# A change to a kernel

A Trainium2 kernel in raw Bass. Each change is traced through the code before it is run; then its result is given, and at the end why.

## The inputs

From the reference program:

~~~python
kernel_name = 'mk_vit_tower_cls_d2_tok_img1024_r4_761f64'
~~~

The reference program's inputs, by name, type and shape:

~~~text
x: float32 [16, 3, 96, 96]
cls_tok: float32 [1, 1, 256]
L0_tok_Wp: float32 [768, 256]
L0_tok_bp: float32 [256]
L0_tok_ln1_g: float32 [768]
L0_tok_ln1_b: float32 [768]
L0_tok_ln2_g: float32 [256]
L0_tok_ln2_b: float32 [256]
L0_attn_Wq: float32 [256, 256]
L0_attn_bq: float32 [256]
L0_attn_Wk: float32 [256, 256]
L0_attn_bk: float32 [256]
L0_attn_Wv: float32 [256, 256]
L0_attn_bv: float32 [256]
L0_attn_Wo: float32 [256, 256]
L0_attn_bo: float32 [256]
L0_ffn_centroids: float32 [8, 256]
L0_ffn_ln_g: float32 [8, 256]
L0_ffn_ln_b: float32 [8, 256]
L0_ffn_w1: float32 [8, 1024, 256]
L0_ffn_b1: float32 [8, 1024]
L0_ffn_w2: float32 [8, 256, 1024]
L0_ffn_b2: float32 [8, 256]
L1_attn_w_q: float32 [256, 256]
L1_attn_w_k: float32 [256, 256]
L1_attn_w_v: float32 [256, 256]
L1_attn_w_o: float32 [256, 256]
L1_ffn_router_w: float32 [256, 8]
L1_ffn_router_b: float32 [8]
L1_ffn_w1: float32 [8, 256, 2048]
L1_ffn_w2: float32 [8, 1024, 256]
~~~

## The kernel

This version passes the check below. Parts that the changes do not touch are left out, as marked.

~~~python
from contextlib import ExitStack
import numpy as np
import concourse.bass as bass
from concourse import mybir
P = 128
IMAGES, CHANNELS, SIDE, PATCH = 16, 3, 96, 16
GRID = SIDE // PATCH
SEQ = GRID * GRID + 1
TOKENS = IMAGES * SEQ
TILES = -(-TOKENS // P)
ROWS = TILES * P
D = 256
DC = D // P
PD = PATCH * PATCH * CHANNELS
PC = PD // P
HEADS, HD = 16, 16
PAIRS = IMAGES // 2
PW = 2 * SEQ
# ... lines 19 to 33 left out
SCALE = HD ** -0.5
# ... lines 35 to 43 left out
def constant_columns():
    p = np.arange(P)[:, None]
    token = np.arange(ROWS).reshape(TILES, P).T
    inv_freq = 1.0 / 10000.0 ** (np.arange(0, HD, 2, dtype=np.float32) / HD)
    angle = np.outer(np.arange(SEQ, dtype=np.float32), inv_freq.astype(np.float32))
    freq = (np.arange(P) % HD) // 2
    sign = np.where(np.arange(P) % 2 == 0, -1.0, 1.0)[:, None]
    q = np.arange(P) % QPAD
    causal = np.where(np.arange(SEQ)[None, :] > q[:, None], NEG, 0.0)
    valid = (token < TOKENS)
    image = np.where(valid, token // SEQ, -1)
    is_patch = valid & (token % SEQ != 0)
    flat = np.arange(ROWS)
    own_block = np.append(np.arange(EXPERTS - 1), LAST_BLOCK)
    tables = {
        "ident": np.eye(P),
        "minus_half": np.full((P, TILES), -0.5),
        "cos": np.cos(angle).T[freq],
# ... lines 62 to 67 stand in the diff
        "pad_slot": np.where(valid, 0, DUMP + token - TOKENS),
        "earlier": np.triu(np.ones((P, P)), 1),
        "ones": np.ones((P, P)),
        "first": (valid[:, :, None] * (EXPERTS - np.arange(EXPERTS))).reshape(P, -1),
        "full": np.broadcast_to(WIN * np.arange(1, 1 + SPILLS), (P, SPILLS)),
        "own_window": np.broadcast_to(WIN * own_block - 1, (P, EXPERTS)),
        "to_spill": np.broadcast_to(WIN * (STATIC - own_block), (P, EXPERTS)),
        "last_slot": WIN * LAST_BLOCK + p,
        "upto": np.broadcast_to(np.tril(np.ones((EXPERTS, EXPERTS))).reshape(-1), (P, EXPERTS * EXPERTS)),
# ... lines 77 to 84 stand in the diff
    for name, table in tables.items():
        where[name] = (at, at + table.shape[1])
        at += table.shape[1]
    join = lambda ts: np.concatenate([np.asarray(t, np.float32) for t in ts.values()], 1)
    return join(tables), join(row_tables), where
CONST, CONST_ROWS, CONST_AT = constant_columns()
CONST_FIRST = P + TILES
def vit_tower(nc, xp, cls_ln2b, Wp, ln1, bp, ln2_g, const, const_rows, wa0, ba0, wo0, bo0, cent, w1_0, w2_0, par_0, b2_0,
              wa1, router, router_b, w1_1, w2_1, out):
    with ExitStack() as ctx:
        def sb(name, shape, dt=F32):
            return ctx.enter_context(nc.sbuf_tensor(name, shape, dt))
        def sem(name):
            return ctx.enter_context(nc.semaphore(name))
        slots_in = nc.dram_tensor("slots_in", [SLOTS, D], F32)
        slots_out = nc.dram_tensor("slots_out", [SLOTS, D], F32)
        slot_row = nc.dram_tensor("slot_row", [P, TILES], F32)
        cst = sb("cst", [P, CONST.shape[1]])
        def table(name, rows=P):
# ... lines 104 to 110 stand in the diff
        earlier_b = sb("earlier_b", [P, P], BF16)
        ones_b = sb("ones_b", [P, P], BF16)
        arena = sb("arena", [P, RING0 * SLOT0])
        late = arena[:, EARLY0 * SLOT0:]
        patches = late[:, 0:TILES * PD].rearrange("p (t d) -> p t d", d=PD)
        wide = late[:, TILES * PD:TILES * PD + IMAGES * D]
        rest = late[:, TILES * PD + IMAGES * D:]
        patchT = wide[:, 0:PC * ROWS].rearrange("p (c n) -> p c n", n=ROWS)
        vD = wide[0:PW].rearrange("p (i d) -> p i d", d=D)
        wp_s = sb("wp_s", [P, PC, D])
# ... lines 121 to 138 left out
        vT = xd_z[:].rearrange("p a t d -> p (a t d)")[:, 0:DC * IMAGES * 2 * SEQ].rearrange(
            "p (c i o k) -> p c i o k", c=DC, i=IMAGES, o=2)
        xT = sb("xT", [P, DC, ROWS])
        oT = sb("oT", [P, DC, ROWS])
        xqb = sb("xqb", [P, TILES, D], BF16)
        xTb = sb("xTb", [P, DC, ROWS], BF16)
# ... lines 145 to 162 left out
        invT = sb("invT", [P, ROWS])
        wsum = sb("wsum", [P, 4])
        wmean = sb("wmean", [P, 4])
        wscale = sb("wscale", [P, 4])
        qk_scale = sb("qk_scale", [P, 1])
        qr, kr = (patches[:].rearrange("p t d -> p (t d)")[:, i * DC * ROWS:(i + 1) * DC * ROWS].rearrange("p (c n) -> p c n", n=ROWS)
                  for i in range(2))
        qW = sb("qW", [P, 2, DC, 2, QPAD])
        pT = rest[0:PW, 0:2 * 8 * P].rearrange("p (b g n) -> p b g n", b=2, g=8)
        vM = rest[0:PW, 2 * 8 * P:2 * 8 * P + 4 * D].rearrange("p (b j d) -> p b j d", b=2, j=2)
        kM = rest[:, 2 * 8 * P + 4 * D:2 * 8 * P + 4 * D + 16 * DC * SEQ].rearrange("p (b c j a k) -> p b c j a k", b=2, c=DC, j=2, a=4)
        sc = sb("sc", [P, 2, 2, 8 * SEQ])
# ... lines 175 to 181 stand in the diff
        gate = sb("gate", [P, TILES])
        r1 = sb("r1", [P, TILES, EXPERTS + 1])
        rsmall = sb("rsmall", [P, TILES])
        hot = sb("hot", [P, TILES + 1, EXPERTS], BF16)
        rank = sb("rank", [P, TILES, EXPERTS])
        cmp = sb("cmp", [P, 2 * TILES * IMAGES])
        nwin = sb("nwin", [P, EXPERTS])
        wend = sb("wend", [P, EXPERTS])
        wbeg = sb("wbeg", [P, EXPERTS])
        winexp = sb("winexp", [P, SPILLS + 3])
# ... lines 192 to 210 left out
        slot_of_token = sc[:].rearrange("p b r n -> p (b r n)")[:, 0:ROWS]
        psum = ctx.enter_context(nc.psum_tensor("psum", [P, 8, 512], F32))
        block = None
        S = {}
        def s(name):
            if name not in S:
                S[name] = sem(name)
            return S[name]
# ... lines 219 to 240 left out
        def loads(sp):
# ... lines 242 to 248 left out
            for dst, src in ((bp_s, bp), (ln2g_s, ln2_g)):
                sp.dma_start(dst[:], src.rearrange("(a d) -> a d", a=1).to_broadcast([P, D])).then_inc(s("in_rows"), 16)
            sp.dma_start(cls_s[:], cls_ln2b[:]).then_inc(s("in_rows"), 16)
            sp.dma_start(cst[:, CONST_FIRST:], const[:, CONST_FIRST:]).then_inc(s("in_const"), 16)
            sp.dma_start(cst_rows[:], const_rows[:]).then_inc(s("in_const"), 16)
# ... lines 254 to 289 left out
        def rows_vector(layer):
            kind, dst = (1, xd) if layer == 0 else (0, x)
            for i in range(ON_SCALAR, TILES):
                nc.vector.tensor_scalar(dst[:, i, :], h[:, i, :], mv[:, i, 0:1], rstd_both[:, kind, i:i + 1],
                                        ALU.subtract, ALU.mult).then_inc(s("rows_normed"), 1)
        def rows_scalar(act, layer):
            kind, dst = (1, xd) if layer == 0 else (0, x)
            act.wait_ge(s("shift_ready"), 1 + 2 * layer)
            for i in range(ON_SCALAR):
                nc.scalar.activation(dst[:, i, :], h[:, i, :], ACT.Identity, bias=shift_both[:, kind, i:i + 1],
# ... lines 300 to 306 left out
        def embed_vector(dve, do):
            nc.vector.memset(zero[:], 0.0).then_inc(s("zeros"), 1)
            do(nc.vector.memset(oT[:], 0.0))
# ... lines 310 to 328 left out
            for stage, i in EMBED_STAGES:
# ... lines 330 to 348 left out
                elif stage == "h":
# ... lines 350 to 352 left out
                    do(nc.vector.tensor_tensor(rstd_of("y", i), rstd_of("y", i), table("is_patch")[:, i:i + 1], ALU.mult))
# ... lines 354 to 370 left out
        def embed_gpsimd(pool):
            pool.wait_ge(s("in_first"), 16)
            for n, (kind, i) in enumerate(EMBED_POWERS):
                k = POWERS_OF[kind]
                pool.wait_ge(s("veps_ready"), n + 1)
                nc.gpsimd.tensor_tensor(rstd3[:, k, i:i + 1], veps3[:, k, i:i + 1], table("minus_half")[:, 0:1],
                                        ALU.pow).then_inc(s("rstd_ready"), 1)
        def two_banks(c):
            b = 2 * (c % 2)
            return psum[:, b:b + 2, :].rearrange("p b n -> p (b n)")[:, 0:ROWS]
# ... lines 381 to 385 left out
        def embed_scalar(act, do):
            act.wait_ge(s("in_embed"), 32)
            for c in range(PC):
                nc.scalar.activation(wpg_s[:, c, :], wp_s[:, c, :], ACT.Copy, scale=ln1_s[:, 0, c:c + 1]).then_inc(s("wpg_ready"), 1)
            for i in range(TILES):
                act.wait_ge(s("patchT_ps"), i + 1)
                nc.scalar.activation(patchT[:, :, i * P:(i + 1) * P], patch_banks(i).rearrange("p (c n) -> p c n", n=P),
                                     ACT.Copy).then_inc(s("patchT"), 1)
                if i == 0:
                    act.wait_ge(s("in_first"), 16)
                    nc.scalar.activation(identb[:], ident, ACT.Copy)
            act.wait_ge(s("in_const"), 32)
            nc.scalar.activation(earlier_b[:], table("earlier"), ACT.Copy)
            nc.scalar.activation(ones_b[:], table("ones"), ACT.Copy)
            nc.scalar.activation(causal_b[:], table("causal"), ACT.Copy).then_inc(s("identb_ready"), 1)
# ... lines 401 to 403 left out
        def turn_embedded_tensor(pe, i):
            pe.wait_ge(s("x_normed"), i + 1)
            for c in range(DC):
                last = nc.tensor.transpose(bank(turned_bank(i))[:, c * P:(c + 1) * P], x[:, i, c * P:(c + 1) * P], ident)
            last.then_inc(s("turned_ps"), 1)
        def turn_embedded_scalar(act, i):
            act.wait_ge(s("turned_ps"), i + 1)
            nc.scalar.activation(xT[:, :, i * P:(i + 1) * P], bank(turned_bank(i))[:, 0:DC * P].rearrange("p (c n) -> p c n", n=P),
                                 ACT.Copy).then_inc(s("turned"), 1)
        def embed_tensor(pe):
# ... lines 414 to 430 left out
            def row_constants(i):
                if i >= 2:
                    pe.wait_ge(s("h_made"), i - 1)
                nc.tensor.matmul(psum[:, 6 + i % 2, 0:D], patch_row[:, i * P:(i + 1) * P], cls_s[:],
# ... lines 435 to 469 left out
        def turn_scalar(act, dst, turned):
            for i in range(TILES):
                act.wait_ge(s("turned_ps"), turned * TILES + i + 1)
                nc.scalar.activation(dst[:, :, i * P:(i + 1) * P], psum[:, i, 0:DC * P].rearrange("p (c n) -> p c n", n=P),
                                     ACT.Copy).then_inc(s("turned"), 1)
        swapped = patches[:].rearrange("p t d -> p (t d)")[:, 2 * DC * ROWS:2 * DC * ROWS + 4 * HALF].rearrange("p (s n) -> p s n", n=HALF)
        def bank(b, parts=P):
            return psum[0:parts, b, :]
        def keep_warm(pe, b, count):
            for _ in range(count):
                nc.tensor.matmul(bank(b)[:, 0:8 * SEQ], identb[:], causal_b[:], start=True, stop=True)
        def attention(layer):
            done = layer * PAIRS
            read = layer * (PAIRS + 2) + 2
# ... lines 484 to 491 left out
            by_key = [("t", p) for p in range(PAIRS)]
# ... lines 493 to 504 left out
            def project_tensor(pe, first=0, end=len(units)):
                for n in range(first, end):
# ... lines 507 to 521 left out
                    if unit[0] == "t":
                        p = unit[1]
                        pe.wait_ge(s("v_read" + L), DC * (p // (PAIRS // 2) + 1))
                        for j in range(2):
                            for c in range(DC):
                                last = nc.tensor.transpose(
                                    unit_psum(n, PW)[:, j * D + c * P:j * D + (c + 1) * P],
# ... lines 529 to 535 left out
            def values_twice(c, half):
                return vT[:, c, half * IMAGES // 2:(half + 1) * IMAGES // 2, :, :]
            def twice(tokens):
                return tokens.rearrange("p (i o k) -> p i o k", o=1, k=SEQ).to_broadcast([P, IMAGES // 2, 2, SEQ])
# ... lines 540 to 550 left out
            def rotate_vector(dve, half):
                images = lambda a: a.rearrange("p (i k) -> p i k", k=SEQ)
                over_images = lambda name: table(name).rearrange("p (o k) -> p o k", o=1).to_broadcast([P, IMAGES // 2, SEQ])
# ... lines 554 to 578 left out
            def project_scalar(act):
                for n, unit in enumerate(units):
# ... lines 581 to 591 left out
                        nc.scalar.activation(rotated_part(turns.index(unit)), unit_psum(n)[:, 0:HALF], ACT.Identity,
                                             bias=ba0_s[:, g, c:c + 1]).then_inc(s("qk_read" + L), 1)
                    if unit[0] == "t":
                        p = unit[1]
                        act.wait_ge(s("unit" + L), n + 1)
                        nc.scalar.activation(vD[:, 2 * p:2 * p + 2, :], unit_psum(n, PW).rearrange("p (j d) -> p j d", d=D),
                                             ACT.Copy).then_inc(s("t_read" + L), 1)
            def scores_psum(buf):
                return psum[:, 2 * buf:2 * buf + 2, 0:8 * SEQ]
            def scores_tensor(pe, p, buf):
# ... lines 602 to 608 stand in the diff
                        rows = slice(64 * j, 64 * j + QPAD)
                        for r in range(2):
                            if layer == 0:
                                block = slice(64 * r, 64 * r + QPAD)
                                nc.tensor.matmul(bank(2 * buf + r)[rows, columns], identb[block, block], causal_b[block, columns],
                                                 start=True, stop=False)
                            last = nc.tensor.matmul(bank(2 * buf + r)[rows, columns], qW[64 * r:64 * r + 64, buf, c, j, :],
                                                    kM[64 * r:64 * r + 64, buf, c, j, :, :].rearrange("p a k -> p (a k)"),
                                                    start=(layer == 1), stop=True)
                last.then_inc(s("sc_ps"), 1)
            def early(p):
                return isinstance(p, int) and p < 2
            def turn_probs_tensor(pe, p, buf):
                pe.wait_ge(s("exp"), done + p + 1)
                if not (isinstance(p, int) and p == 0):
                    pe.wait_ge(s("pT_ready"), done + p)
                for g in range(8):
                    last = nc.tensor.transpose(bank(4 + g // 4, PW)[:, (g % 4) * P:(g % 4 + 1) * P],
                                               prob[:, buf, 2 * g:2 * g + 2, :].rearrange("p a k -> p (a k)"), ident)
                last.then_inc(s("pT_ps"), 1)
            def output_tensor(pe, p, buf):
                pe.wait_ge(s("pT_ready"), done + p + 1)
                pe.wait_ge(s("vM_ready"), done + p + 1)
                dst = bank(6 + buf)
                for g in range(8):
                    r, c, hp = g // 4, (g // 2) % 2, g % 2
                    row = 64 * r + 32 * hp
                    for j in range(2):
# ... lines 637 to 646 stand in the diff
                    project_tensor(pe, 0, LATE + 2)
                    pe.wait_ge(s("t_read" + L), PAIRS)
                    scores_tensor(pe, 0, 0)
                    project_tensor(pe, LATE + 2)
                    scores_tensor(pe, 1, 1)
                else:
                    project_tensor(pe)
                for kind in ("qk", "t", "v"):
                    pe.wait_ge(s(f"{kind}_read" + L), read_count(len(units), kind))
                if layer == 1:
                    keep_warm(pe, 6, 8)
                    scores_tensor(pe, 0, 0)
# ... lines 659 to 668 stand in the diff
                    pe.wait_ge(s("o_read"), read + min(PAIRS, -(-(i + 1) * P // PW)))
                    if i == TILES - 1:
                        pe.wait_ge(s("pT_ready"), done + PAIRS)
                    for c in range(DC):
                        if layer == 0:
                            last = nc.tensor.matmul(tile_bank(i), oT[:, c, i * P:(i + 1) * P], wo0_s[:, c, :], start=(c == 0), stop=(c == DC - 1))
                        else:
                            last = nc.tensor.transpose(tile_bank(i)[:, c * P:(c + 1) * P], oT[:, c, i * P:(i + 1) * P], ident)
# ... lines 677 to 685 stand in the diff
                finish(3)
                keep_warm(pe, 5, 4)
                finish(4)
            def softmax_vector(dve, p, buf):
                heads = lambda a: a.rearrange("p r (n k) -> p r n k", k=SEQ)
                dve.wait_ge(s("sc_ps"), done + p + 1)
                nc.vector.reduce_max(smax[:, buf], heads(scores_psum(buf)), AX.X).then_inc(s("smax"), 1)
                dve.wait_ge(s("smax"), done + p + 1)
                if not early(p):
                    dve.wait_ge(s("exp"), done + p - 1)
# ... lines 696 to 714 stand in the diff
                    residual_bias_vector(dve, do)
                else:
# ... lines 717 to 731 stand in the diff
                if not early(p):
                    pool.wait_ge(s("sc_ps"), done + p - 1)
                pair = lambda a: a[:, :, bass.ds(p * PW, PW)].rearrange("p c (j k) -> p c j k", k=SEQ)
                nc.gpsimd.tensor_copy(qW[:, buf, :, :, 0:SEQ], pair(qr))
                for c in range(DC):
                    last = nc.gpsimd.tensor_tensor(
                        kM[:, buf, c, :, :, :],
                        kr[:, c, bass.ds(p * PW, PW)].rearrange("p (j o k) -> p j o k", o=1, k=SEQ).to_broadcast([P, 2, 4, SEQ]),
                        table("head4").rearrange("p (o a u) -> p o a u", o=1, u=1).to_broadcast([P, 2, 4, SEQ]), ALU.mult)
                last.then_inc(s("kM_ready"), 1)
            def gpsimd(pool):
# ... lines 743 to 747 left out
                if layer == 0:
                    add_gpsimd(pool, 1)
                pool.wait_ge(s("rotated") if layer == 0 else s("qk_read" + L), len(turns))
                with pool.Fori(2, PAIRS // 2) as u:
                    for b in range(2):
                        spread_gpsimd(pool, u * 2 + b, b)
            def mask_values_scalar(act, p, buf):
                act.wait_ge(s("o_read"), read + p - 1)
                of_heads = lambda a, odd: a.rearrange("p j (n a d) -> p (j n) a d", a=2, d=HD)[:, :, odd, :]
                for odd in range(2):
# ... lines 758 to 763 stand in the diff
                    if not early(p):
                        act.wait_ge(s("pT_ps"), done + p - 1)
                    nc.scalar.activation(prob[:, buf].rearrange("p n k -> p (n k)"), sc[:, buf].rearrange("p r n -> p (r n)"), ACT.Exp,
                                         scale=SCALE if layer == 0 else qk_scale[:, 0:1]).then_inc(s("exp"), 1)
                    if not (isinstance(p, int) and p == 0):
# ... lines 769 to 777 stand in the diff
                act.wait_ge(s("t_read" + L), PAIRS)
                step(0, 0)
                step(1, 1)
                with act.Fori(1, PAIRS // 2 - 1) as u:
                    for b in range(2):
# ... lines 783 to 788 stand in the diff
        def moe(layer):
            L = f"_m{layer}"
            F1 = FF * (1 + layer)
            w1, w2 = (w1_0, w2_0) if layer == 0 else (w1_1, w2_1)
            logit_w = cent_s if layer == 0 else router_s
            HC = F1 // P
            SLOT, EARLY, RING = (SLOT0, EARLY0, RING0) if layer == 0 else (SLOT1, EARLY1, RING1)
            LOOPED, EXTRA, LAST = STATIC % RING, EXPERTS % RING, (EXPERTS - 1) % RING
            def w1_slot(slot):
                return arena[:, slot * SLOT:slot * SLOT + DC * F1]
# ... lines 799 to 808 left out
            def tail_windows(engine, body):
                engine.wait_ge(s("table"), 1 + layer)
                count, pairs = load_count(engine), load_pairs(engine)
                with engine.Fori(0, pairs) as u:
# ... lines 813 to 816 left out
            def logits_tensor(pe):
                def logits(i):
                    pe.wait_ge(s("turned"), (1 + layer) * TILES + i + 1)
                    for c in range(DC):
                        last = nc.tensor.matmul(bank(7)[:, i * EXPERTS:(i + 1) * EXPERTS], xT[:, c, i * P:(i + 1) * P],
# ... lines 822 to 829 left out
                keep_warm(pe, 6, 8)
                pe.wait_ge(s("hot"), 1 + layer)
                ranks = bank(5)[:, 0:(TILES + 1) * EXPERTS]
# ... lines 833 to 837 left out
                keep_warm(pe, 4, 4)
            def route_vector(dve, do):
# ... lines 840 to 845 left out
                logits = bank(7)[:, 0:TILES * EXPERTS].rearrange("p (t e) -> p t e", e=EXPERTS)
# ... lines 847 to 857 left out
                do(nc.vector.tensor_tensor(mark, mark, table("first").rearrange("p (t e) -> p t e", e=EXPERTS), ALU.mult))
# ... lines 859 to 869 left out
                ranks = bank(5)[:, 0:TILES * EXPERTS].rearrange("p (t e) -> p t e", e=EXPERTS)
                do(nc.vector.scalar_tensor_tensor(out=rank[:], in0=ranks, scalar=1.0, in1=picked, op0=ALU.add, op1=ALU.mult))
                for b in range(2):
                    for i in range(TILES):
                        nc.vector.tensor_scalar(chosen[:, i, b * WIN:(b + 1) * WIN], table("slot"), rank[:, i, b:b + 1], None,
                                                ALU.is_equal).then_inc(s("chosen"), 1)
                counts = bank(5)[:, TILES * EXPERTS:(TILES + 1) * EXPERTS]
                c5 = cmp[:, 0:EXPERTS * SPILLS].rearrange("p (e t) -> p e t", t=SPILLS)
                placed = do.post(nc.vector.tensor_tensor(mark, rank[:], per_expert(table("own_window")), ALU.add))
                do(nc.vector.tensor_tensor(c5, counts.rearrange("p (e o) -> p e o", o=1).to_broadcast([P, EXPERTS, SPILLS]),
                                           table("full").rearrange("p (o t) -> p o t", o=1).to_broadcast([P, EXPERTS, SPILLS]), ALU.is_gt))
                do(nc.vector.reduce_sum(nwin[:], c5, AX.X))
                c8 = cmp[:, EXPERTS * SPILLS:EXPERTS * (SPILLS + EXPERTS)].rearrange("p (e f) -> p e f", f=EXPERTS)
                do(nc.vector.tensor_tensor(c8, table("upto").rearrange("p (e f) -> p e f", f=EXPERTS),
# ... lines 884 to 886 left out
                do(nc.vector.scalar_tensor_tensor(out=wbeg[:], in0=wbeg[:], scalar=float(WIN), in1=table("to_spill"), op0=ALU.mult, op1=ALU.add))
# ... lines 888 to 893 left out
                do(nc.vector.tensor_tensor(slot_f[:], slot_f[:], table("pad_slot"), ALU.add))
                nc.vector.tensor_copy(slot_i[:], slot_f[:]).then_inc(s("slots"), 1)
            def tables_vector(dve, do):
                cw = cmp[:, 0:(SPILLS + 2) * EXPERTS].rearrange("p (w e) -> p w e", e=EXPERTS)
                do(nc.vector.tensor_tensor(cw, wend[:].rearrange("p (o e) -> p o e", o=1).to_broadcast([P, SPILLS + 2, EXPERTS]),
                                           table("window").rearrange("p (w o) -> p w o", o=1).to_broadcast([P, SPILLS + 2, EXPERTS]), ALU.is_le))
# ... lines 900 to 912 left out
                dve.sem_inc(s("table"), 1)
# ... lines 914 to 919 left out
                do(nc.vector.reciprocal(gate[:], gate[:]))
# ... lines 921 to 932 left out
            def dispatch_gpsimd(pool):
# ... lines 934 to 937 left out
                for i in range(TILES):
                    pool.indirect_dma_start(out=slots_in[:, :], out_offset=bass.IndirectOffsetOnAxis(ap=slot_i[:, i:i + 1], axis=0),
                                            in_=rows[:, i, :], in_offset=None).then_inc(s("dispatched" + L), 16)
                def store(w, u, b):
                    pool.wait_ge(s("z_ready" + L), w + 1)
                    pool.dma_start(slots_out[bass.ds(w * WIN, WIN), :], zw[:, b, :]).then_inc(s(f"z_stored{b}" + L), 16)
# ... lines 944 to 949 left out
                nc.gpsimd.tensor_tensor(stored[:], table("ones")[0:1, 0:1], table("ones")[0:1, 0:1], ALU.mult).then_inc(s("all_stored"), 1)
                pool.wait_ge(s("all_stored"), layer + 1)
                for i in range(TILES):
                    pool.indirect_dma_start(out=z[:, i, :], out_offset=None, in_=slots_out[:, :],
                                            in_offset=bass.IndirectOffsetOnAxis(ap=slot_gi[:, i:i + 1], axis=0)).then_inc(s(f"z_back{i}"), 16)
            def load_weights(sp, e, slot):
                for dst, src in ((w1_slot(slot), w1), (w2_slot(slot), w2)):
                    sp.dma_start(dst, src[bass.ds(e, 1), :, :].rearrange("e p n -> (e p) n")).then_inc(s(f"w_in{slot}" + L), 16)
# ... lines 958 to 964 left out
            def load_b2(sp, e, b):
                if layer == 0:
                    sp.dma_start(b2_s[:, b, :], b2_0[bass.ds(e, 1), :].to_broadcast([P, D])).then_inc(s(f"b2_in{b}"), 16)
            def weights_sync(sp):
                sp.wait_ge(s("o_ps"), (1 + layer) * PAIRS)
# ... lines 970 to 976 left out
                sp.dma_start(slot_of_token, slot_row.rearrange("p t -> (p t)").rearrange("(a n) -> a n", a=1).to_broadcast([P, ROWS])).then_inc(s("row_in"), 16)
# ... lines 978 to 989 left out
                def load(w, u, b, slot, spilt):
                    e = sp.value_load(winexp_i[0:1, bass.ds(spilt, 1)], min_val=0, max_val=EXPERTS - 1)
                    sp.wait_ge(s("xw_used" + L), u * 2 + EXPERTS)
                    sp.dma_start(xw[:, b, :], slots_in[bass.ds(w * WIN, WIN), :]).then_inc(s(f"xw_in{b}" + L), 16)
                    if layer == 0:
                        sp.wait_ge(s("hid_ready" + L), (w - 1) * FC)
                        sp.dma_start(par_s[:, EXPERTS if b == 1 else STATIC, :], par_0[bass.ds(e, 1), :, :].rearrange("e p n -> (e p) n")).then_inc(s(f"par_in{b}"), 16)
# ... lines 997 to 1001 left out
                sp.wait_ge(s("table"), 1 + layer)
                count, pairs = load_count(sp), load_pairs(sp)
                with sp.Fori(0, pairs) as u:
# ... lines 1005 to 1010 left out
            def turned_rows(b):
                return bank(7 * b)[:, 0:DC * P]
            def expert_tensor(pe):
# ... lines 1014 to 1026 left out
                def hidden(rows, slot, hids):
                    w1v = w1_slot(slot).rearrange("p (k f) -> p k f", f=F1)
                    for f in range(FC):
# ... lines 1030 to 1033 left out
                        for part in range(1 + layer):
                            for k in range(DC):
                                last = nc.tensor.matmul(bank(1 + f % 4)[:, part * WIN:(part + 1) * WIN],
# ... lines 1037 to 1039 left out
                def output(into, slot, hids):
                    w2v = w2_slot(slot).rearrange("p (f n) -> p f n", n=D)
                    for f in range(FC):
                        pe.wait_ge(s("hid_ready" + L), hids + f + 1)
                        last = nc.tensor.matmul(bank(into)[:, 0:D], hid[:, f, :], w2v[:, f, :], start=(f == 0), stop=(f == FC - 1))
# ... lines 1045 to 1080 left out
                for i in range(TILES):
                    nc.tensor.matmul(bank(1 + i)[:, 0:D], in_last[:, i * P:(i + 1) * P], zw_last[:], start=True, stop=True).then_inc(s("y_moe"), 1)
            def expert_vector(dve, do):
                def rows_out(b, turned_count, hids, gains, dst=None):
# ... lines 1085 to 1088 left out
                    dst = xwT[:, b] if dst is None else dst
                    if layer == 0:
                        for c in range(DC):
                            last = nc.vector.tensor_scalar(dst[:, c, :], turned[:, c, :], par_s[:, gains, c:c + 1],
                                                           par_s[:, gains, DC + c:DC + c + 1], ALU.mult, ALU.add)
                    else:
                        last = nc.vector.tensor_copy(dst, turned)
                    last.then_inc(s("xwT_ready" + L), 1)
                def gated(b, acts):
                    for f in range(FC):
                        dve.wait_ge(s("act_ready" + L), acts + f + 1)
                        nc.vector.tensor_tensor(hid[:, f, :], bank(1 + f % 4)[:, WIN:2 * WIN], act_a[:, f % 2, :],
                                                ALU.mult).then_inc(s("hid_ready" + L), 1)
                def rows_back(b, done, stored_count, b2_count):
                    dve.wait_ge(s("win_done" + L), done)
                    if stored_count is not None:
                        dve.wait_ge(s(f"z_stored{b}" + L), stored_count)
                    if layer == 0:
                        dve.wait_ge(s(f"b2_in{b}"), b2_count)
                        nc.vector.tensor_tensor(zw[:, b, :], bank(5 + b)[:, 0:D], b2_s[:, b, :], ALU.add).then_inc(s("z_ready" + L), 1)
                    else:
                        nc.vector.tensor_copy(zw[:, b, :], bank(5 + b)[:, 0:D]).then_inc(s("z_ready" + L), 1)
# ... lines 1111 to 1113 left out
                for e in range(STATIC):
# ... lines 1115 to 1129 left out
                    if e == 2:
                        dve.wait_ge(s("row_in"), 16 + 16 * layer)
                        nc.vector.tensor_scalar(in_last[:].rearrange("k (t p) -> k t p", p=P), slot_of_token.rearrange("k (p t) -> k t p", t=TILES), table("last_slot"), None, ALU.is_equal).then_inc(s("in_last"), 1)
# ... lines 1133 to 1149 left out
                if layer == 0:
                    dve.wait_ge(s("in_moe0"), 48)
                    nc.vector.tensor_tensor(zw_last[:], bank(0)[:, 0:D], b2_last, ALU.add).then_inc(s("z_last"), 1)
                else:
                    nc.vector.tensor_copy(zw_last[:], bank(0)[:, 0:D]).then_inc(s("z_last"), 1)
                    do.until(add_gathered(TILES - 1))
                return add_gathered
            def expert_scalar(act):
                def window(acts, done, gains):
                    for f in range(FC):
                        act.wait_ge(s("hid_ps" + L), acts + f + 1)
                        src = bank(1 + f % 4)[:, 0:WIN]
                        if layer == 0:
                            if f == 0 and done is not None:
                                act.wait_ge(s("win_done" + L), done)
                            last = nc.scalar.activation(hid[:, f, :], src, ACT.Relu, bias=par_s[:, gains, 2 * DC + f:2 * DC + f + 1])
                            last.then_inc(s("hid_ready" + L), 1)
                        else:
                            if done is not None:
# ... lines 1169 to 1190 left out
        def weight_means_vector(dve):
            dve.wait_ge(s("wsum_ps"), 1)
            nc.vector.tensor_scalar(wbar[:], bank(5)[:, 484:500].rearrange("p (a e) -> p a e", e=EXPERTS), -1.0 / D, None,
                                    ALU.mult).then_inc(s("wbar_ready"), 1)
            nc.vector.tensor_scalar(wmean[:], bank(5)[:, 500:504], 1.0 / (D * D), 1e-5, ALU.mult, ALU.max).then_inc(s("wmean_ready"), 1)
        def weight_scales_vector(dve, do):
            dve.wait_ge(s("wmean_ready"), 1)
            do(nc.vector.reciprocal(wscale[:], wmean[:]))
# ... lines 1199 to 1202 left out
            do(nc.vector.tensor_tensor(qk_scale[:], wmean[:, 0:1], wmean[:, 1:2], ALU.mult))
            do(nc.vector.tensor_scalar(qk_scale[:], qk_scale[:], SCALE, None, ALU.mult))
        def quant_weights_vector(dve, do, part):
# ... lines 1206 to 1213 left out
            if part == 2:
                dve.sem_inc(s("wq1_ready"), 1)
        def quant_weights_tensor(pe):
# ... lines 1217 to 1220 left out
            for a, columns in enumerate((cent_s, router_s)):
                for c in range(DC):
                    nc.tensor.matmul(bank(5)[:, 484 + a * EXPERTS:484 + (a + 1) * EXPERTS], table("ones"), columns[:, c, :],
                                     start=(c == 0), stop=(c == DC - 1))
            nc.tensor.matmul(bank(5)[:, 500:504], table("ones"), wsum[:], start=True, stop=True).then_inc(s("wsum_ps"), 1)
        def image_sums(kinds):
            return bank(7)[:, 0:kinds * IMAGES].rearrange("p (a m) -> p a m", m=IMAGES)
        def of_tokens_vector(dve, do, tag, kinds, into):
            dve.wait_ge(s("img_ps" + tag), 1)
            picked = cmp[:, 0:TILES * kinds * IMAGES].rearrange("p (t a m) -> p t a m", a=kinds, m=IMAGES)
            own = table("of_image").rearrange("p (t m) -> p t m", m=IMAGES)
            for a in range(kinds):
                last = do.post(nc.vector.tensor_tensor(picked[:, :, a, :], own, image_sums(kinds)[:, a:a + 1, :].to_broadcast([P, TILES, IMAGES]),
# ... lines 1234 to 1236 left out
        def gains_vector(dve, do, top, scale):
            do(nc.vector.tensor_tensor(amax[:], high[:], scale, ALU.mult))
            do(nc.vector.tensor_scalar(amax[:], amax[:], 1e-5, None, ALU.max))
            inverted = do.post(nc.vector.reciprocal(act_s[:], amax[:]))
# ... lines 1241 to 1260 left out
        def quant_rows_vector(dve, do, add):
# ... lines 1262 to 1274 left out
            do(nc.vector.reciprocal(stat2[:, :, 0], veps[:]))
            nc.vector.tensor_tensor(stat2[:, :, 1], stat2[:, :, 0], mv[:, :, 1], ALU.mult).then_inc(s("stat_x1"), 1)
            for i in range(TILES):
                dve.wait_ge(s("centred_rows"), i + 1)
                extremes = do.post(nc.vector.tensor_reduce(high[:, i:i + 1], x[:, i, :], AX.X, ALU.max, apply_absolute_value=True))
                if i == 1:
                    of_tokens_vector(dve, do, "_x1", 1, tokstat[:, :, 0:1])
                    nc.vector.tensor_scalar(veps_both[:, 1], tokstat[:, :, 0], 1.0 / SEQ, EPS, ALU.mult, ALU.add).then_inc(s("veps_ready"), 1)
# ... lines 1283 to 1288 left out
        def quant_out_vector(dve, do):
# ... lines 1290 to 1298 left out
            for i in range(TILES):
                do.post(nc.vector.tensor_reduce(high[:, i:i + 1], tile_bank(i), AX.X, ALU.max))
                if i == 2:
                    of_tokens_vector(dve, do, "_o1", 2, tokstat[:])
                    do(nc.vector.tensor_scalar(tokstat[:], tokstat[:], 1.0 / SEQ, None, ALU.mult))
# ... lines 1304 to 1319 left out
        def quant_tensor(pe, tag):
            if tag == "_x1":
                pe.wait_ge(s("z_back3"), 16)
            keep_warm(pe, 6, WARM_MATMULS)
            pe.wait_ge(s("stat" + tag), 1)
            statistics = [stat2[:, :, 1]] if tag == "_x1" else [mv[:, :, 0], stat2[:, :, 1]]
            for a, values in enumerate(statistics):
                for i in range(TILES):
                    last = nc.tensor.matmul(image_sums(2)[:, a, :], values[:, i:i + 1].to_broadcast([P, P]),
                                            table("of_image")[:, i * IMAGES:(i + 1) * IMAGES], start=(i == 0), stop=(i == TILES - 1))
            last.then_inc(s("img_ps" + tag), 1)
            keep_warm(pe, 6, WARM_MATMULS)
# ... lines 1332 to 1336 left out
            for i in range(TILES):
# ... lines 1338 to 1343 left out
                if tag == "_x1":
                    keep_warm(pe, 4, 1)
# ... lines 1346 to 1351 left out
        def quant_scalar(act, tag):
            def scaled(i):
                if tag == "_x1":
                    made = nc.scalar.activation(z[:, i, :], x[:, i, :], ACT.Copy, scale=act_s[:, i:i + 1])
# ... lines 1356 to 1358 left out
            def channel_major(i):
                act.wait_ge(s("xqT_ps" + tag), i + 1)
                nc.scalar.activation(xTb[:, :, i * P:(i + 1) * P], turned_bf16(i).rearrange("p (c n) -> p c n", n=P),
                                     ACT.Copy).then_inc(s("xqT" + tag), 1)
            act.wait_ge(s("gain" + tag), 1)
            scaled(1)
            if tag == "_x1":
                nc.scalar.activation(spread[:], inv_s[:].rearrange("p (t o) -> p t o", o=1).to_broadcast([P, TILES, P]),
                                     ACT.Copy).then_inc(s("spread"), 1)
            scaled(3)
            for i in range(TILES):
                channel_major(i)
                if i == 0 and tag == "_x1":
                    act.wait_ge(s("invT_ps"), 1)
                    nc.scalar.activation(invT[:], two_banks(0), ACT.Copy).then_inc(s("invT_ready"), 1)
# ... lines 1374 to 1389 left out
        def _(pool):
            powers = [NORMS]
            def power(kind=0):
                pool.wait_ge(s("veps_ready"), powers[0] + 1)
                nc.gpsimd.tensor_tensor(rstd_both[:, kind], veps_both[:, kind], table("minus_half"), ALU.pow).then_inc(s("rstd_ready"), 1)
# ... lines 1395 to 1445 left out
        def _(dve):
# ... lines 1447 to 1456 left out
            def add_expert(i):
                do.until(add_gathered(i))
                dve.wait_ge(s("y_moe"), i + 1)
                return nc.vector.scalar_tensor_tensor(out=h[:, i, :], in0=bank(1 + i)[:, 0:D], scalar=gate[:, i:i + 1], in1=h[:, i, :],
# ... lines 1461 to 1465 left out
            do(nc.vector.tensor_scalar(rsmall[:], inv_s[:], wmean[:, 3:4], None, ALU.mult))
# ... lines 1467 to 1473 left out
            for i in range(TILES):
                dve.wait_ge(s("y_moe"), TILES + i + 1)
                nc.vector.scalar_tensor_tensor(out=h[:, i, :], in0=bank(1 + i)[:, 0:D], scalar=gate[:, i:i + 1], in1=h[:, i, :],
                                               op0=ALU.mult, op1=ALU.add).then_inc(s("out_ready"), 1)
def kernel(**inputs):
# ... lines 1479 to 1481 left out
    def rows(w):
        return w.reshape(w.shape[0] // P, P, *w.shape[1:]).swapaxes(0, 1)
    def col(v):
        return v.reshape(-1, P).T
    patches = a["x"].reshape(IMAGES, CHANNELS, GRID, PATCH, GRID, PATCH).transpose(0, 2, 4, 3, 5, 1).reshape(IMAGES, SEQ - 1, PD)
    xp = np.zeros((ROWS, PD), np.float32)
    xp[:TOKENS].reshape(IMAGES, SEQ, PD)[:, 1:] = patches
    wq, wk, wv = a["L0_attn_Wq"], a["L0_attn_Wk"], a["L0_attn_Wv"]
    bq, bk, bv = a["L0_attn_bq"], a["L0_attn_bk"], a["L0_attn_bv"]
    e1 = a["L0_ffn_w1"].transpose(0, 2, 1).reshape(EXPERTS, DC, P, FF).transpose(0, 2, 1, 3)
    e2 = a["L0_ffn_w2"].transpose(0, 2, 1).reshape(EXPERTS, FC, P, D).transpose(0, 2, 1, 3)
    f1 = a["L1_ffn_w1"].reshape(EXPERTS, DC, P, 2 * FF).transpose(0, 2, 1, 3)
    f2 = a["L1_ffn_w2"].reshape(EXPERTS, FC, P, D).transpose(0, 2, 1, 3)
    by_expert = lambda v: v.reshape(EXPERTS, -1, P).transpose(0, 2, 1)
    arrays = {
        "xp": rows(xp),
        "cls_ln2b": np.stack([a["cls_tok"].reshape(D), a["L0_tok_ln2_b"]]),
# ... lines 1499 to 1509 left out
        "w1_0": e1.reshape(EXPERTS, P, DC * FF),
        "w2_0": e2.reshape(EXPERTS, P, FC * D),
# ... lines 1512 to 1516 left out
        "w1_1": f1.reshape(EXPERTS, P, DC * 2 * FF),
        "w2_1": f2.reshape(EXPERTS, P, FC * D),
# ... lines 1519 to 1528 left out
    return got.results[0]["out"].reshape(IMAGES, SEQ, D)
~~~

## The check

Each version is built for the chip and then run in the instruction-level simulator with its race detector on. The run must end, and the outputs must be finite and agree with the reference within bounds. A version can fail by a data race, a semaphore race, a deadlock, NaN or inf, wrong values, a read of memory that it has not written, or a refusal by the build. The simulator fills memory that was never written with NaN and refuses most reads of bytes that still belong to an earlier tile.

## Change 1, to the kernel above

~~~diff
--- before.py
+++ after.py
@@ -62,6 +62,7 @@
         "sin": sign * np.sin(angle).T[freq],
         "causal": np.tile(causal, (1, 8)),
         "head4": ((p // HD) % 4 == np.arange(4)[None, :]),
+        "head_sum": (np.arange(46)[None, :] == 14 + p // SEQ),
         "head2": ((p // SEQ) == (np.arange(D)[None, :] // HD) % 2),
         "of_image": (image[:, :, None] == np.arange(IMAGES)).reshape(P, -1),
         "is_patch": is_patch,
@@ -77,8 +78,11 @@
         "slot": np.broadcast_to(1 + np.arange(WIN), (P, WIN)),
         "window": np.broadcast_to(np.arange(SPILLS + 2), (P, SPILLS + 2)),
     }
+    row, chunk = np.arange(P)[None, :], np.arange(DC)[:, None]
+    head_of_row = (8 * (row // 64) + 4 * chunk + 2 * ((row // 32) % 2) + (row // HD) % 2).reshape(-1)
     row_tables = {
         "image_of": (flat // SEQ)[None, :] == np.arange(IMAGES)[:, None],
+        "head_rows": (head_of_row[None, :] == np.arange(IMAGES)[:, None]),
         "patch_row": np.pad(np.stack([(flat % SEQ == 0), (flat % SEQ != 0)]), ((0, IMAGES - 2), (0, 0))),
     }
     where, at = {}, 0
@@ -104,7 +108,7 @@
             a, b = CONST_AT[name]
             return cst[0:rows, a:b]
         cst_rows = sb("cst_rows", CONST_ROWS.shape)
-        image_of, patch_row = cst_rows[:, 0:ROWS], cst_rows[0:2, ROWS:2 * ROWS]
+        image_of, head_rows, patch_row = cst_rows[:, 0:ROWS], cst_rows[:, ROWS:ROWS + DC * P], cst_rows[0:2, ROWS + DC * P:]
         ident = table("ident")
         identb = sb("identb", [P, P], BF16)
         causal_b = sb("causal_b", [P, 8 * SEQ], BF16)
@@ -175,7 +179,7 @@
         prob = sb("prob", [P, 2, HEADS, SEQ])
         hid = prob[:].rearrange("p b n k -> p (b n k)")[:, 0:FC * WIN].rearrange("p (f n) -> p f n", n=WIN)
         smax = sb("smax", [P, 2, 2, 8])
-        srec = sb("srec", [P, DC * PW])
+        srec = sb("srec", [HEADS, 2, PW])
         lg = sb("lg", [P, TILES, EXPERTS])
         lmax = sb("lmax", [P, TILES])
         lexp = sb("lexp", [P, TILES, EXPERTS])
@@ -602,7 +606,8 @@
                 pe.wait_ge(s("kM_ready"), done + p + 1)
                 if not early(p):
                     pe.wait_ge(s("sc_read"), done + p - 1)
-                keep_warm(pe, 2 * buf, 2 + 2 * layer)
+                if layer == 1:
+                    keep_warm(pe, 2 * buf, 1)
                 for c in range(DC):
                     columns = slice(c * 4 * SEQ, (c + 1) * 4 * SEQ)
                     for j in range(2):
@@ -637,10 +642,17 @@
                         nc.tensor.matmul(dst[row:row + 32, c * PW + j * SEQ:c * PW + (j + 1) * SEQ],
                                          vM[:, buf, j, c * P + row:c * P + row + 32],
                                          pT[:, buf, g, 64 * j:64 * j + SEQ], start=True, stop=True, tile_position=(0, row))
-                    last = nc.tensor.matmul(dst[row:row + 32, (DC + c) * PW:(DC + c + 1) * PW], table("head2", PW)[:, 0:2 * HD],
+                for g in range(8):
+                    last = nc.tensor.matmul(dst[0:32, 2 * DC * PW:(2 * DC + 1) * PW], table("head_sum", PW)[:, 14 - 2 * g:46 - 2 * g],
                                             pT[:, buf, g, :].rearrange("p (j q) -> p j q", j=2)[:, :, 0:SEQ],
-                                            start=True, stop=True, tile_position=(0, row))
+                                            start=(g == 0), stop=(g == 7), tile_position=(0, 0))
                 last.then_inc(s("o_ps"), 1)
+            def spread_sums_tensor(pe, p, buf):
+                pe.wait_ge(s("srec"), done + p + 1)
+                for c in range(DC):
+                    last = nc.tensor.matmul(bank(6 + buf)[:, (DC + c) * PW:(DC + c + 1) * PW], head_rows[:, c * P:(c + 1) * P],
+                                            srec[:, buf, :], start=True, stop=True)
+                last.then_inc(s("rec_ps"), 1)
             def tensor(pe):
                 pe.wait_ge(s("identb_ready"), 1)
                 if layer == 0:
@@ -659,10 +671,17 @@
                     scores_tensor(pe, 1, 1)
                 keep_warm(pe, 6, 10)
                 turn_probs_tensor(pe, 0, 0)
-                with pe.Fori(1, PAIRS // 2) as u:
+                for p in (2, 3):
+                    scores_tensor(pe, p, p % 2)
+                    if p == 3:
+                        spread_sums_tensor(pe, 0, 0)
+                    turn_probs_tensor(pe, p - 1, 1 - p % 2)
+                    output_tensor(pe, p - 2, p % 2)
+                with pe.Fori(2, PAIRS // 2) as u:
                     for b in range(2):
                         p = u * 2 + b
                         scores_tensor(pe, p, b)
+                        spread_sums_tensor(pe, p - 3, 1 - b)
                         turn_probs_tensor(pe, p - 1, 1 - b)
                         output_tensor(pe, p - 2, b)
                 def finish(i):
@@ -677,9 +696,12 @@
                     last.then_inc(s("finished" + L), 1)
                 pe.wait_ge(s("sc_read"), done + PAIRS - 1)
                 finish(0)
+                spread_sums_tensor(pe, PAIRS - 3, 1)
                 turn_probs_tensor(pe, PAIRS - 1, 1)
                 output_tensor(pe, PAIRS - 2, 0)
                 output_tensor(pe, PAIRS - 1, 1)
+                spread_sums_tensor(pe, PAIRS - 2, 0)
+                spread_sums_tensor(pe, PAIRS - 1, 1)
                 finish(1)
                 finish(2)
                 keep_warm(pe, 5, 4)
@@ -696,19 +718,19 @@
                 nc.vector.tensor_tensor(heads(sc[:, buf]), heads(scores_psum(buf)),
                                         smax[:, buf].rearrange("p r (n o) -> p r n o", o=1).to_broadcast([P, 2, 8, SEQ]),
                                         ALU.subtract).then_inc(s("sc_read"), 1)
+            def sums_vector(dve, p, buf):
+                dve.wait_ge(s("o_ps"), done + p + 1)
+                nc.vector.reciprocal(srec[:, buf, :], bank(6 + buf, HEADS)[:, 2 * DC * PW:(2 * DC + 1) * PW]).then_inc(s("srec"), 1)
             def output_vector(dve, p, buf):
-                dve.wait_ge(s("o_ps"), done + p + 1)
-                nc.vector.reciprocal(srec[:], bank(6 + buf)[:, DC * PW:2 * DC * PW]).then_inc(s("srec"), 1)
-                dve.wait_ge(s("srec"), done + p + 1)
+                dve.wait_ge(s("raw"), done + p + 1)
+                dve.wait_ge(s("rec_ps"), done + p + 1)
                 dst = oT[:, :, bass.ds(p * PW, PW)]
-                raw = bank(6 + buf)[:, 0:DC * PW].rearrange("p (c n) -> p c n", n=PW)
-                rec = srec[:].rearrange("p (c n) -> p c n", n=PW)
+                rec = bank(6 + buf)[:, DC * PW:2 * DC * PW].rearrange("p (c n) -> p c n", c=DC)
                 if layer == 0:
-                    nc.vector.tensor_tensor(dst, raw, rec, ALU.mult).then_inc(s("o_read"), 1)
+                    nc.vector.tensor_tensor(dst, rec, dst, ALU.mult).then_inc(s("o_read"), 1)
                 else:
-                    nc.vector.scalar_tensor_tensor(out=dst, in0=raw, scalar=wmean[:, 2:3], in1=rec, op0=ALU.mult,
+                    nc.vector.scalar_tensor_tensor(out=dst, in0=rec, scalar=wmean[:, 2:3], in1=dst, op0=ALU.mult,
                                                    op1=ALU.mult).then_inc(s("o_read"), 1)
-                dve.wait_ge(s("o_read"), read + p + 1)
             def vector(dve, do):
                 if layer == 0:
                     rotate_vector(dve, 0)
@@ -717,15 +739,24 @@
                     project_vector(dve)
                 for p in range(2):
                     softmax_vector(dve, p, p)
-                    nc.vector.memset(srec[:, 0:1], 0.0).then_inc(s("o_read"), 1)
+                    dve.sem_inc(s("o_read"), 1)
                 if layer == 0:
                     rotate_vector(dve, 1)
                 dve.wait_ge(s("o_read"), read)
-                with dve.Fori(1, PAIRS // 2) as u:
+                for p in (2, 3):
+                    softmax_vector(dve, p, p % 2)
+                    if p == 3:
+                        output_vector(dve, 0, 0)
+                    sums_vector(dve, p - 2, p % 2)
+                with dve.Fori(2, PAIRS // 2) as u:
                     for b in range(2):
                         p = u * 2 + b
                         softmax_vector(dve, p, b)
-                        output_vector(dve, p - 2, b)
+                        output_vector(dve, p - 3, 1 - b)
+                        sums_vector(dve, p - 2, b)
+                output_vector(dve, PAIRS - 3, 1)
+                sums_vector(dve, PAIRS - 2, 0)
+                sums_vector(dve, PAIRS - 1, 1)
                 output_vector(dve, PAIRS - 2, 0)
                 output_vector(dve, PAIRS - 1, 1)
             def spread_gpsimd(pool, p, buf):
@@ -758,6 +789,10 @@
                     last = nc.scalar.activation(of_heads(vM[:, buf], odd), of_heads(vD[:, bass.ds(p * 2, 2), :], odd), ACT.Copy,
                                                 scale=table("head2", PW)[:, odd * HD:odd * HD + 1])
                 last.then_inc(s("vM_ready"), 1)
+            def raw_scalar(act, p, buf):
+                act.wait_ge(s("o_ps"), done + p + 1)
+                nc.scalar.activation(oT[:, :, bass.ds(p * PW, PW)], bank(6 + buf)[:, 0:DC * PW].rearrange("p (c n) -> p c n", c=DC),
+                                     ACT.Copy).then_inc(s("raw"), 1)
             def scalar(act):
                 def step(p, buf):
                     act.wait_ge(s("sc_read"), done + p + 1)
@@ -769,9 +804,9 @@
                         mask_values_scalar(act, p - 1, 1 - buf)
                     if isinstance(p, int) and p == PAIRS - 1:
                         mask_values_scalar(act, p, buf)
+                    if not early(p):
+                        raw_scalar(act, p - 2, buf)
                     act.wait_ge(s("pT_ps"), done + p + 1)
-                    if not early(p):
-                        act.wait_ge(s("o_ps"), done + p - 1)
                     nc.scalar.activation(pT[:, buf], psum[0:PW, 4:6, :].rearrange("p b (g n) -> p (b g) n", n=P),
                                          ACT.Copy).then_inc(s("pT_ready"), 1)
                 project_scalar(act)
@@ -783,6 +818,8 @@
                         step(u * 2 + b, b)
                 step(PAIRS - 2, 0)
                 step(PAIRS - 1, 1)
+                raw_scalar(act, PAIRS - 2, 0)
+                raw_scalar(act, PAIRS - 1, 1)
             return tensor, vector, gpsimd, scalar, swap_sync
         attn0 = attention(0)
         attn1 = attention(1)
~~~

### Trace

1. Hunks in diff order.
 - Tables: adds `head_sum` (46 columns of `cst`) and `head_rows` (DC*P = 256 columns of `cst_rows`).
 - `cst_rows` slices: `head_rows` goes between `image_of` and `patch_row`.
 - `srec`: [128, 148] becomes [16, 2, 74].
 - `scores_tensor`: fewer `keep_warm` matmuls.
 - `output_tensor`: the per-row sums become one 8-matmul accumulation in bank 6+buf, rows 0:32, columns 296:370. New `spread_sums_tensor` waits `srec`, writes columns 148:296 and increments `rec_ps`.
 - `tensor`: pairs 2 and 3 are peeled, the loop is `Fori(2, 4)`, and spreads come three pairs behind.
 - Vector: new `sums_vector`. `output_vector` now waits `raw` and `rec_ps` and works in place on `oT`.
 - `vector`: memset becomes `sem_inc`, the loop is peeled, a tail is added.
 - Scalar: new `raw_scalar` increments `raw`. In `step` it replaces the bare `o_ps` wait. Two tail calls are added.

2. Are the tables consistent? SEQ = 37, PW = 74. `head_sum` has its ones at column 14 + p//37. The slice `14 - 2 * g:46 - 2 * g` is 32 wide for g = 0 (14:46) through g = 7 (0:32), and the one lands on output row 2g + p//37, the head number. `head_of_row` is 8r+4c+2hp+a, and g = 4r+2c+hp in `output_tensor` gives 2g + a, the same number. `row_tables` inserts `head_rows` second, so `ROWS:ROWS + DC * P` is right and the rest is `patch_row`. `minus_half` and `ident` still lead `tables`, so `CONST_FIRST` holds.

3. Operands: `head_rows` is [16,128] and `srec[:, buf, :]` is [16,74], both on partitions 0:16. Output is fp32, 74 columns, ending at 296; the sums end at 370, inside 512. The reciprocal reads `bank(6 + buf, HEADS)`, rows 0:16, which the sums matmuls wrote. `output_vector` has one PSUM input, `rec`, and one SBUF input, `dst`. All legal. SBUF growth is about 1.2 KiB in the tables (46 and 256 columns), and `srec` stays at 148 fp32 per partition.

4. Does the accumulation group lose its bits? `start=(g == 0)` clears the bits of quadrant 0 in that bank. The raw matmuls there are single `start=True, stop=True` ones already issued, and clearing leaves data. The following seven add to set bits, and no other `start=True` falls between them. The sums are sound.

5. First trips, layer 0 (`done` = 0, `read` = 2). Vector makes `o_read` = 2. Step 1 does `mask_values_scalar(act, 0, 0)`, which needs `o_read` ≥ 1. PE p = 2 does `output_tensor(0)`, so `o_ps` = 1. ACT step 2 masks pair 1 (`o_read` ≥ 2), then `raw_scalar(0)` gives `raw` = 1. Vector p = 2 does `sums_vector(0)`, so `srec` = 1. PE p = 3 spreads pair 0, so `rec_ps` = 1. Vector p = 3 does `output_vector(0)`, so `o_read` = 3. ACT step 3 masks pair 2 and needs 2+2-1 = 3, which is met.

6. Does bank 6 get overwritten too early? `output_tensor(2)` waits `vM_ready` ≥ 3. That mask waited `o_read` ≥ 3, thus `output_vector(0)`, thus `raw` ≥ 1 and `rec_ps` ≥ 1. Closed by that chain. `srec[:, 0]` is rewritten by `sums_vector(2)` after `output_vector(1)`, which waited `rec_ps` ≥ 2, later than spread 0. `pT` reuse lost `act.wait_ge(s("o_ps"), done + p - 1)`, but `raw_scalar(p - 2)` waits the same value just before.

7. Do ACT and the other engines share a bank at once? `raw_scalar(0)` and `sums_vector(0)` both wait only `o_ps` ≥ 1 and both read bank 6, quadrant 0 included. `spread_sums_tensor(0)` waits only `srec` and writes columns 148:296 of the same bank while ACT may still read 0:148. The Trainium skill's PSUM page says any two engines on one bank × quadrant collide, reads against reads and disjoint columns included. By bytes there is no overlap: 0:148, 148:296 and 296:370 are disjoint, and the in-place `oT` is ordered by `raw`. This is a possible bank conflict, dependent on timing and on how the detector counts.

8. Middle trip p = 5. ACT step 5 masks pair 4 and needs `o_read` ≥ 5, so `output_vector(0..2)`. Vector p = 5 does `output_vector(2)`, needing `raw` ≥ 3; `raw_scalar(2)` was in step 4. Then ACT does `raw_scalar(3)`. It progresses. In general `mask(p-1)` needs `output_vector(p-3)`, which needs `raw_scalar(p-3)` from step p-1, one step earlier.

9. Last trip, `step(PAIRS - 1, 1)`, p = 7. The order on ACT is exp(7), `mask_values_scalar(act, 6, 0)`, then under `p == PAIRS - 1` also `mask_values_scalar(act, 7, 1)`, and only then `raw_scalar(act, 5, 1)`.
 - mask(6) waits 2+6-1 = 7: outputs 0..4. Vector p = 7 runs `output_vector(4)`, needing `raw` ≥ 5; `raw_scalar(4)` was in step 6. Met.
 - mask(7) waits `read + p - 1` = 8: outputs 0..5.

10. Who brings `o_read` from 7 to 8? Only `output_vector(dve, PAIRS - 3, 1)`, p = 5, after the loop. It waits `raw` ≥ 0+5+1 = 6. Steps 2 to 6 issued `raw_scalar` 0 to 4, so `raw` is 5. The sixth increment is `raw_scalar(act, 5, 1)`, behind mask(7) on ACT. ACT waits for `o_read` = 8, Vector waits for `raw` = 6, and neither can move.

11. Can another increment rescue it? `o_read` receives two `sem_inc`s and one increment per output, and layer 1's `read` = 12 matches 2+8 after layer 0 plus 2 more. No spare exists. `raw` is incremented in `raw_scalar` alone. The former code ran output 5 in Vector's p = 7 trip on `o_ps` alone, so mask(7) was satisfiable; the new `raw` dependency closes the cycle. PE also stops at `output_tensor(7)`, which needs `vM_ready` ≥ 8.

12. Weighing: the cycle in layer 0's last step holds on every schedule. The bank sharing of step 7 could be met earlier, at pair 0, but depends on overlap and on detection by bank rather than by bytes. The forecast is a hang between ACT and Vector in the first attention layer, with a PSUM bank conflict as the alternative.

Verdict before the run: it deadlocks (chance of passing: 4 in 100).

### Result

The version failed with a data race.

~~~text
PsumBankConflict: PSUM bank conflict (core 0): Activation READ(psum) and the earlier DVE READ(psum) both use PSUM bank 6, partitions 0-31, and nothing orders them: the earlier instruction is DVE instruction #126 and engine Activation is only synchronized with DVE instructions through #125.
Prior Instruction I-4745 : DVE Reciprocal wait:S[o_ps]>=1 out=[dt.float32@srec_set:[[148, 16], [1, 74]]] in=[dt.float32@psum_set+3368:[[4096, 16], [1, 74]]]  update:S[srec]++1
Current Instruction I-1110 : ACT Activation out=[dt.float32@oT_set:R[Activation_tmp_1108][[1280, 128], [640, 2], [1, 74]]] in=[dt.float32@psum_set+3072:[[4096, 128], [1, 148]], 0, 1, 0] func=ActivationFunctionType.Copy  update:S[raw]++1
~~~

## Trying a fix

Step 7 found this conflict: the Activation read at +3072 is `raw_scalar`, the DVE Reciprocal at +3368 is `sums_vector`, both on bank 6, partitions 0-31, after `o_ps` >= 1. Reading after `raw` also guards the spread. Steps 9 and 10 name the hidden cycle, so raw 5 precedes mask 7.

~~~diff
--- before.py
+++ after.py
@@ -721,4 +721,5 @@
             def sums_vector(dve, p, buf):
                 dve.wait_ge(s("o_ps"), done + p + 1)
+                dve.wait_ge(s("raw"), done + p + 1)
                 nc.vector.reciprocal(srec[:, buf, :], bank(6 + buf, HEADS)[:, 2 * DC * PW:(2 * DC + 1) * PW]).then_inc(s("srec"), 1)
             def output_vector(dve, p, buf):
@@ -803,8 +804,8 @@
                     if not (isinstance(p, int) and p == 0):
                         mask_values_scalar(act, p - 1, 1 - buf)
+                    if not early(p):
+                        raw_scalar(act, p - 2, buf)
                     if isinstance(p, int) and p == PAIRS - 1:
                         mask_values_scalar(act, p, buf)
-                    if not early(p):
-                        raw_scalar(act, p - 2, buf)
                     act.wait_ge(s("pT_ps"), done + p + 1)
                     nc.scalar.activation(pT[:, buf], psum[0:PW, 4:6, :].rearrange("p b (g n) -> p (b g) n", n=P),
~~~

Each pair now runs raw copy, reciprocal, spread, output on its bank, every link carried by `raw`, `srec` or `rec_ps`. The new wait closes no cycle: `raw_scalar(p - 2)` needs output p - 3, which Vector issues before sums p - 2. In the last step raw 5 lets sums 5, spread 5 and output 5 run, and mask 7 then has its count of 8. Left-out lines and a later hidden conflict remain the risk; a pass is likely. Chance of passing: 82 in 100.

The patched version passed the check.

The pass confirms that the two edits together satisfy the check; the patched version was not run on a chip. The `raw` wait cures the conflict and orders the spread through `srec`. It gives up the overlap of copy and reciprocal, which the shared bank forbids anyway, and keeps the whole change. The move in `step` was not tested alone, so the cycle it removes rests on the count. `sums_vector` keeps an `o_ps` wait that `raw` now implies.

## Why change 1 failed

The rule comes from the message, and the Trainium skill's PSUM page agrees: two engines must not access one bank and quadrant together, reads against reads included.

Before the change VectorE alone read the output banks, and ScalarE only waited for `o_ps`.

A chip would be at risk too. One semaphore value releases both reads, and where they overlap that page reports `PSUM_COLLISION` and mostly wrong data. Not run on a chip.

The trace in hindsight. Step 7 found the exact pair, "both wait only `o_ps` ≥ 1 and both read bank 6". It then called it "possible", dependent on timing and on "how the detector counts". Step 12 ranked it below the hang.

The message reports missing order, not a measured overlap. The pair is met at pair 0, while the cycle needs pair 7, so the conflict had to come first.

The cycle of steps 9 to 11 recounts correctly. It is a likely second fault, never run by itself. The patched version lacks it, because `raw_scalar(act, p - 2, buf)` now precedes `mask_values_scalar(act, p, buf)`. Step 7's spread conflict, also never reported by a run, is gone: the spread waits for `srec`, and the reciprocal that increments it now waits for `raw`.

To carry over. When one PSUM reader is split between ScalarE and VectorE, look for a semaphore that orders the two on each shared bank and quadrant, even for reads of disjoint columns. Rank such an unordered pair by where it first occurs, ahead of a deadlock in a later trip.
